# A change to a kernel

A Trainium2 kernel in raw Bass. Each change is traced through the code before it is run; then its result is given, and at the end why.

## The inputs

The reference program's inputs, by name, type and shape:

~~~text
x: float32 [64, 64, 128]
ctx_1024: float32 [64, 64, 128]
L0_attn_Wq: float32 [128, 1024]
L0_attn_Wk: float32 [128, 1024]
L0_attn_Wv: float32 [128, 1024]
L0_attn_Wo: float32 [1024, 128]
L0_xattn_wq_w: float32 [128, 128]
L0_xattn_wq_b: float32 [128]
L0_xattn_wk_w: float32 [128, 128]
L0_xattn_wk_b: float32 [128]
L0_xattn_wv_w: float32 [128, 128]
L0_xattn_wv_b: float32 [128]
L0_xattn_wo_w: float32 [128, 128]
L0_xattn_wo_b: float32 [128]
L0_ffn_router_w: float32 [8, 128]
L0_ffn_gate_w: float32 [8, 352, 128]
L0_ffn_up_w: float32 [8, 352, 128]
L0_ffn_down_w: float32 [8, 128, 352]
L1_attn_norm_in_w: float32 [128]
L1_attn_conv_w: float32 [128, 1, 4]
L1_attn_conv_b: float32 [128]
L1_attn_Wq: float32 [128, 512]
L1_attn_Wk: float32 [128, 512]
L1_attn_Wv: float32 [128, 512]
L1_attn_Wo: float32 [512, 128]
L1_attn_Wspike: float32 [128, 512]
L1_attn_Wau: float32 [128, 64]
L1_attn_bau: float32 [64]
L1_attn_Wad: float32 [64, 512]
L1_attn_bad: float32 [512]
L1_attn_alpha_spike: float32 [1, 8, 64]
L1_attn_Wbeta: float32 [128, 8]
L1_attn_bbeta: float32 [8]
L1_attn_beta_spike: float32 [1, 8, 64]
L1_attn_head_norm_w: float32 [8, 64]
L1_attn_Wu1: float32 [128, 64]
L1_attn_bu1: float32 [64]
L1_attn_Wu2: float32 [64, 128]
L1_attn_bu2: float32 [128]
L1_attn_ff_norm_w: float32 [128]
L1_attn_Wff1: float32 [128, 512]
L1_attn_Wff3: float32 [128, 512]
L1_attn_Wff2: float32 [512, 128]
L1_xattn_igate_kernel: float32 [384, 4]
L1_xattn_igate_bias: float32 [4]
L1_xattn_fgate_kernel: float32 [384, 4]
L1_xattn_fgate_bias: float32 [4]
L1_xattn_outnorm_scale: float32 [128]
L1_ffn_ln_g: float32 [128]
L1_ffn_ln_b: float32 [128]
L1_ffn_rW: float32 [128, 8]
L1_ffn_rb: float32 [8]
L1_ffn_W1: float32 [8, 128, 256]
L1_ffn_b1: float32 [8, 256]
L1_ffn_W2: float32 [8, 256, 128]
L1_ffn_b2: float32 [8, 128]
~~~

## The kernel

This version passes the check below. Parts that the changes do not touch are left out, as marked.

~~~python
from contextlib import ExitStack
import numpy as np
import concourse.bass as bass
from concourse import mybir
F32 = mybir.dt.float32
BF16 = mybir.dt.bfloat16
U8 = mybir.dt.uint8
I32 = mybir.dt.int32
ALU = mybir.AluOpType
ACT = mybir.ActivationFunctionType
AX = mybir.AxisListType.X
B, S, D = 64, 64, 128
GB = 8
NG = B // GB
T = GB * S
NP = GB // 2
NT_ALL = NG * T // 128
# ... lines 18 to 21 left out
TILES0 = (NT_ALL * 128 + E0 * 127) // 128
# ... lines 23 to 29 left out
SMALL = [("bq", 4), ("bk", 4), ("bv", 4), ("bo", 1), ("norm_in", 1), ("conv_w", 4), ("conv_b", 1), ("bau", 1),
         ("bad", HDP), ("asp", HDP), ("bbeta", HDP), ("headw", HDP), ("bu1", 1), ("bu2", 1), ("ffw", 1),
         ("outnorm", D), ("lng", 1), ("lnb", 1), ("rb", E1), ("b1", 2 * E1), ("rank8", 8),
# ... lines 33 to 41 left out
    def link(ins):
        count[0] += 1
        ins.then_inc(sem, 1)
        eng.wait_ge(sem, count[0])
    return link
def build(nc, x, ctxT, ctx_tok, small, const, cmask, cmaskT, lmask, sel, norm_sel, w_self, w_cross, w_moe0, w_delta, w_moe1, b2, out,):
    with ExitStack() as top:
        stage, runs = [""], [0]
        def sb(name, shape, dt=F32, ctx=top):
            return ctx.enter_context(nc.sbuf_tensor(f"{stage[0]}{name}", shape, dt))
        bank = [top.enter_context(nc.psum_tensor(f"bank{i}", [128, 512], F32)) for i in range(8)]
# ... lines 53 to 63 left out
        region = [sb(f"weights{i}_sb", [128, E0 * W_C]) for i in range(2)]
        wA = region[0][:, 0:4096].rearrange("p (i n) -> p i n", i=4)
        wB = region[0][:, 4096:6144].rearrange("p (i n) -> p i n", i=4)
        wC = region[1][:, :].rearrange("p (e n) -> p e n", e=E0)
# ... lines 68 to 82 stand in the diff
        xc = sb("centred", [128, T])
        sq = sb("squared", [128, T])
        rs = sb("rstd", [128, T])
        z = sb("normed", [128, T])
        def col(name, i=0, n=1, p=128):
            at, _ = SMALL_AT[name]
            return sm[0:p, at + i:at + i + n]
        MEAN, BLOCKSUM, IDENT = (cst[:, i, :] for i in range(3))
        with ExitStack() as ctx:
            loaded = ctx.enter_context(nc.semaphore("weights_loaded"))
            with nc.Block() as block:
                @block.sync
                def _(sp):
                    loads = [(sm[:, :], small), (cst[:, :, :], const), (self_[:, :, :], sel), (b2s[:, :], b2),
                             (lm[:, :, :], lmask), (nsel[:, :, :], norm_sel), (xc[:, :], cmask), (sq[:, :], cmaskT),
                             (wA[:, :, :], w_self)]
                    for dst, src in loads:
                        sp.dma_start(dst, src).then_inc(loaded, 16)
# ... lines 101 to 109 stand in the diff
                    v.tensor_copy(cm[:, :], xc[:, :])
                    v.tensor_copy(cmT[:, :], sq[:, :])
                    v.tensor_copy(identb[:, :], IDENT)
                    v.tensor_copy(selb[:, :, :], self_[:, :, :])
                    v.tensor_copy(lmi[:, :, :], lm[:, :, :])
            nc.all_engine_barrier(sems_to_clear=loaded)
        def run_stage(tag, names, body):
            runs[0] += 1
            stage[0] = f"{tag}{runs[0]}_"
            with ExitStack() as ctx:
                s = {n: ctx.enter_context(nc.semaphore(f"{stage[0]}{n}")) for n in names.split()}
                with nc.Block() as block:
                    body(ctx, s, block)
                numbers = [x.num for x in s.values()]
                nc.all_engine_barrier(sems_to_clear=range(min(numbers), max(numbers) + 1))
        LN = "ln_mean ln_centred ln_squared ln_var ln_std ln_rstd ln_out "
        HALVES = [slice(0, T // 2), slice(T // 2, T)]
# ... lines 127 to 129 left out
        def ln_pe(pe, s, src, n=1, rms=False):
            if not rms:
                for k, c in enumerate(HALVES):
                    pe.matmul(bank[MEAN_BANKS[k]][:, c], MEAN, src[:, c], start=True, stop=True).then_inc(s["ln_mean"], 1)
            for k, c in enumerate(HALVES):
                pe.wait_ge(s["ln_squared"], nth(n, k))
                pe.matmul(bank[VAR_BANKS[k]][:, c], MEAN, sq[:, c], start=True, stop=True).then_inc(s["ln_var"], 1)
        def ln_act(act, s, src=None, n=1, rms=False, eps=LN_EPS, then=None):
            act.preload_act_table(ACT.Sqrt)
            for k, c in enumerate(HALVES):
# ... lines 140 to 142 left out
            for k, c in enumerate(HALVES):
# ... lines 144 to 148 left out
        def ln_reciprocal(dve, s, n):
            for k, c in enumerate(HALVES):
                dve.wait_ge(s["ln_std"], nth(n, k))
                dve.reciprocal(rs[:, c], rs[:, c]).then_inc(s["ln_rstd"], 1)
        def ln_dve(dve, s, src, dst, n=1):
            for k, c in enumerate(HALVES):
                dve.wait_ge(s["ln_mean"], nth(n, k))
                dve.tensor_tensor(xc[:, c], src[:, c], bank[MEAN_BANKS[k]][:, c], ALU.subtract).then_inc(s["ln_centred"], 1)
            ln_reciprocal(dve, s, n)
            for k, c in enumerate(HALVES):
# ... lines 159 to 163 left out
        with nc.Block() as block:
            @block.vector
            def _(v):
                for eps, tile in eps_tiles.items():
                    v.memset(tile, eps)
        def attention(g, cross):
            NT = 4 if cross else 8
# ... lines 171 to 179 left out
            def body(ctx, s, block):
# ... lines 181 to 197 left out
                        val[:, m, c * 512:(c + 1) * 512], None
                if not cross:
                    @block.sync
# ... lines 201 to 209 stand in the diff
                    if not cross:
                        pe.wait_ge(s["x_in"], 32)
                    elif g == 0:
                        pe.wait_ge(cross_loaded, 16)
                    ln_pe(pe, s, xg[:, :])
                    pe.wait_ge(s["ln_out"], 1)
                    for j in range(n_proj):
                        if j >= 2:
                            pe.wait_ge(s["proj_evac_act" if j % 2 == 0 else "proj_evac_dve"], j // 2)
                        lhsT, rhs, _, _ = projection(j)
# ... lines 220 to 240 left out
                    def transposed(u):
# ... lines 242 to 244 left out
                        for i in range(4):
                            last = pe.transpose(bank[4 + u % 2][:, i * 128:(i + 1) * 128],
                                                p[:, u % 2, i * 128:(i + 1) * 128], IDENT)
                        last.then_inc(s["probs_t"], 1)
                    def values(u):
                        bp, half = divmod(u, 2)
                        pe.wait_ge(s["probs_t_evac"], u + 1)
                        if u >= 1:
                            pe.wait_ge(s["out_evac"], u)
# ... lines 254 to 271 left out
                    pe.wait_ge(s["out_evac"], NU + cross)
# ... lines 273 to 277 left out
                def _(act):
                    ln_act(act, s, then=ACT.Exp)
                    for j in range(0, n_proj, 2):
                        act.wait_ge(s["proj"], j + 1)
                        _, _, dst, bias = projection(j)
                        if cross and bias:
                            act.activation(dst, bank[0][:, :], ACT.Identity, bias=col(*bias)).then_inc(s["proj_evac_act"], 1)
                        else:
                            act.activation(dst, bank[0][:, :], ACT.Copy).then_inc(s["proj_evac_act"], 1)
                    def pt_evac(u):
                        act.wait_ge(s["probs_t"], u + 1)
                        if u >= 2:
                            act.wait_ge(s["attended"], u - 1)
                        act.activation(pT[:, u % 2, :], bank[4 + u % 2][:, :], ACT.Copy).then_inc(s["probs_t_evac"], 1)
                    for u in range(NU):
                        act.wait_ge(s["shifted"], u + 1)
                        act.activation(p[:, u % 2, :], p[:, u % 2, :], ACT.Exp, scale=float(scale)).then_inc(s["exp"], 1)
                        if u >= 1:
                            pt_evac(u - 1)
                    pt_evac(NU - 1)
                @block.vector
                def _(dve):
                    ln_dve(dve, s, xg[:, :], z[:, :])
                    for j in range(1, n_proj, 2):
                        dve.wait_ge(s["proj"], j + 1)
                        _, _, dst, bias = projection(j)
                        if cross and bias:
                            dve.tensor_scalar(dst, bank[1][:, :], col(*bias), None, ALU.add).then_inc(s["proj_evac_dve"], 1)
                        else:
                            dve.tensor_copy(dst, bank[1][:, :]).then_inc(s["proj_evac_dve"], 1)
                    def evac(u):
                        bp, half = divmod(u, 2)
                        dve.wait_ge(s["attended"], u + 1)
                        for b in range(2):
                            tok = (2 * bp + b) * S
                            if cross:
                                r = slice(64 * half, 64 * half + 64)
# ... lines 315 to 318 left out
                        last.then_inc(s["out_evac"], 1)
                    def shift(u):
# ... lines 321 to 328 left out
                        dve.tensor_tensor(pr, ps, mx[:, i, :].unsqueeze(2).to_broadcast([128, 8, S]), ALU.subtract)\
                            .then_inc(s["shifted"], 1)
                    shift(0)
                    for u in range(NU):
# ... lines 333 to 337 left out
                        dve.tensor_reduce(sums[:, i, :], pr, AX, ALU.add).then_inc(s["sum"], 1)
# ... lines 339 to 343 left out
                    if cross:
                        dve.wait_ge(s["out_evac"], NU)
                        for m in range(NT):
                            last = dve.tensor_scalar(oT[:, m, :], oT[:, m, :], col("bv", m), None, ALU.add)
                        last.then_inc(s["out_evac"], 1)
                    dve.wait_ge(s["out"], 1)
                    if cross:
                        dve.scalar_tensor_tensor(xg[:, :], bank[0][:, :], col("bo"), xg[:, :], ALU.add, ALU.add)
                    else:
                        dve.tensor_tensor(xg[:, :], xg[:, :], bank[0][:, :], ALU.add)
                @block.gpsimd
                def _(pool):
                    for u in range(NU):
                        i = u % 2
                        pr = p[:, i, :].rearrange("p (h k) -> p h k", k=S)
                        pool.wait_ge(s["rsum"], u + 1)
                        pool.tensor_tensor(pr, pr, sums[:, i, :].unsqueeze(2).to_broadcast([128, 8, S]), ALU.mult)\
                            .then_inc(s["probs"], 1)
            run_stage("cross" if cross else "self", LN + "x_in proj proj_evac_act proj_evac_dve scores max shifted exp sum rsum probs probs_t "
# ... lines 363 to 374 stand in the diff
                lnv = sb("log_var", [128, NT], ctx=ctx)
                rstd = sb("rstd_tok", [128, NT], ctx=ctx)
                m1 = sb("best", [128, NT], ctx=ctx)
                oh = sb("one_hot", [128, E, NT], ctx=ctx)
                ohb = sb("one_hot_bf", [128, E, NT], BF16, ctx=ctx)
                rank = sb("rank", [128, E, NT], ctx=ctx)
                incl = sb("tile_prefix", [128, E, NT], ctx=ctx)
                keep = sb("keep", [128, E, NT], ctx=ctx)
                slotf = sb("slot_f", [128, E, NT], ctx=ctx)
                slot_sum = sb("slot_sum", [128, NT], ctx=ctx)
                slot = sb("slot", [128, NT], I32, ctx=ctx)
                cnt_i = sb("count_i", [128, E], I32, ctx=ctx)
                ntf = sb("tiles_f", [128, E], ctx=ctx)
# ... lines 388 to 444 stand in the diff
                        pe.wait_ge(s["z"], j + 1)
                        if j >= 2:
                            pe.wait_ge(s["z_t"], j - 1)
                        for i in range(4):
                            last = pe.transpose(bank[j % 2][:, i * 128:(i + 1) * 128], z_all[:, 4 * j + i, :], IDENT)
                        last.then_inc(s["z_t_ps"], 1)
                    def logits(j):
                        pe.wait_ge(s["z_t"], j + 1)
                        for i in range(4):
                            last = pe.matmul(bank[2][:, (4 * j + i) * E:(4 * j + i + 1) * E], zT[:, j % 2, i * 128:(i + 1) * 128],
                                             col("rw0", 0, E), start=True, stop=True, skip_group_check=True)
                        last.then_inc(s["logits"], 1)
                    to_z_t(0)
                    for j in range(NT // 4):
                        if j + 1 < NT // 4:
                            to_z_t(j + 1)
                        logits(j)
                    pe.wait_ge(s["one_hot"], 1)
                    pe.wait_ge(s["tri"], 1)
                    oh_cols = ohb[:, :, :].rearrange("p e i -> p (e i)")
# ... lines 465 to 470 stand in the diff
                    def fetch(t):
                        chosen[t] = pe.value_load(expert[0:1, t:t + 1], min_val=0, max_val=E - 1)
# ... lines 473 to 483 stand in the diff
                            pe.wait_ge(s["hidden"], t - 1)
                        pe.matmul(bank[2 + t % 2][:, 0:I0], zsT[:, t % 2, :], weights(t, 0, I0), start=True, stop=True)\
                            .then_inc(s["gate"], 1)
                        pe.matmul(bank[4 + t % 2][:, 0:I0], zsT[:, t % 2, :], weights(t, I0, 2 * I0), start=True, stop=True)\
                            .then_inc(s["gate_up"], 1)
                    def hidden_t(t):
# ... lines 490 to 492 left out
                        for c in range(3):
                            last = pe.transpose(bank[6][:, c * 128:(c + 1) * 128], h[:, t % 2, c * 128:(c + 1) * 128], IDENT)
                        last.then_inc(s["hidden_t_ps"], 1)
                    def down(t):
                        pe.wait_ge(s["hidden_t"], t + 1)
                        if t >= 1:
                            pe.wait_ge(s["out_evac"], t)
# ... lines 500 to 508 left out
                    for t in range(TL):
                        if t + 2 < TL:
                            fetch(t + 2)
                            to_z_sorted_t(t + 2)
                        if t + 1 < TL:
# ... lines 514 to 517 left out
                    down(TL - 1)
                @block.scalar
                def _(act):
                    act.preload_act_table_set("natural_log_exp_and_others")
                    for c in range(4):
                        k = slice(8 * c, 8 * c + 8)
                        act.wait_ge(s["moments"], c + 1)
                        act.activation(lnv[:, k], mv[:, k, 1], ACT.Ln, bias=eps_tiles[LN_EPS]).then_inc(s["log_var"], 1)
                        act.wait_ge(s["log_var"], c + 1)
                        act.activation(rstd[:, k], lnv[:, k], ACT.Exp, scale=-0.5).then_inc(s["rstd_guess"], 1)
                        if c >= 1:
                            for j in (2 * c - 2, 2 * c - 1):
                                act.wait_ge(s["z_t_ps"], j + 1)
                                if j >= 2:
                                    act.wait_ge(s["logits"], j - 1)
                                act.activation(zT[:, j % 2, :], bank[j % 2][:, :], ACT.Copy).then_inc(s["z_t"], 1)
                    for j in (6, 7):
                        act.wait_ge(s["z_t_ps"], j + 1)
                        act.wait_ge(s["logits"], j - 1)
                        act.activation(zT[:, j % 2, :], bank[j % 2][:, :], ACT.Copy).then_inc(s["z_t"], 1)
                    act.preload_act_table(ACT.Silu)
                    def hidden_t(t):
                        act.wait_ge(s["hidden_t_ps"], t + 1)
                        if t >= 2:
                            act.wait_ge(s["down"], t - 1)
                        act.activation(hT[:, t % 2, :], bank[6][:, 0:384], ACT.Copy).then_inc(s["hidden_t"], 1)
                    for t in range(TL):
                        act.wait_ge(s["gate"], t + 1)
                        if t >= 2:
                            act.wait_ge(s["hidden"], t - 1)
                        act.activation(sg[:, t % 2, :], bank[2 + t % 2][:, 0:I0], ACT.Silu).then_inc(s["silu"], 1)
                        if t >= 1:
                            hidden_t(t - 1)
                    hidden_t(TL - 1)
                @block.vector
                def _(dve):
                    link = link_of(dve, s["dve"])
                    def moments(c):
# ... lines 556 to 560 left out
                        last.then_inc(s["moments"], 1)
                    def normed(c):
                        dve.wait_ge(s["moments"], c + 1)
                        dve.wait_ge(s["rstd_guess"], c + 1)
                        k = slice(8 * c, 8 * c + 8)
                        link(dve.scalar_tensor_tensor(lnv[:, k], mv[:, k, 1], LN_EPS, rstd[:, k], ALU.add, ALU.mult))
                        link(dve.tensor_tensor(lnv[:, k], lnv[:, k], rstd[:, k], ALU.mult))
                        link(dve.tensor_scalar(lnv[:, k], lnv[:, k], -0.5, 1.5, ALU.mult, ALU.add))
                        link(dve.tensor_tensor(rstd[:, k], rstd[:, k], lnv[:, k], ALU.mult))
                        for i in range(8 * c, 8 * c + 8):
                            last = dve.tensor_scalar(z_all[:, i, :], x_all[:, i, :], mv[:, i, 0:1], rstd[:, i:i + 1],
                                                     ALU.subtract, ALU.mult)
                            if i % 4 == 3:
                                last.then_inc(s["z"], 1)
                    moments(0)
                    for c in range(4):
                        if c + 1 < 4:
# ... lines 578 to 585 stand in the diff
                        return t[:, :].unsqueeze(1).to_broadcast([128, E, NT])
                    def per_expert(t):
                        return t.unsqueeze(2).to_broadcast([128, E, NT])
                    link(dve.tensor_reduce(m1[:, :], lg, AX, ALU.max))
                    link(dve.tensor_tensor(oh[:, :, :], lg.rearrange("p i e -> p e i"), per_tile(m1), ALU.is_equal))
                    link(dve.tensor_tensor(rank[:, :, :], oh[:, :, :], per_expert(col("rank8", 0, E)), ALU.mult))
                    link(dve.tensor_reduce(m1[:, :], by_tile(rank[:, :, :]), AX, ALU.max))
                    dve.tensor_tensor(ohb[:, :, :], rank[:, :, :], per_tile(m1), ALU.is_equal).then_inc(s["one_hot"], 1)
                    dve.wait_ge(s["counts"], 1)
                    tot = bank[4][:, 0:E * NT]
                    link(dve.tensor_tensor_scan(incl[:, :, :].rearrange("p e i -> p (e i)"),
                                                keep[:, :, :].rearrange("p e i -> p (e i)"), tot, 0.0, ALU.mult, ALU.add))
                    link(dve.tensor_scalar(cnt_i[:, :], incl[:, :, NT - 1], 127.0, None, ALU.add))
                    link(dve.tensor_single_scalar(cnt_i[:, :], cnt_i[:, :], 7, ALU.logical_shift_right))
# ... lines 600 to 606 stand in the diff
                    link(dve.tensor_tensor(slotf[:, :, :], slotf[:, :, :],
                                           bank[3][:, 0:E * NT].rearrange("p (e i) -> p e i", e=E), ALU.add))
# ... lines 609 to 618 stand in the diff
                            dve.wait_ge(s["gate_up"], t - 1)
                        dve.tensor_copy(zsT[:, t % 2, :], bank[t % 2][:, 0:128]).then_inc(s["zs_t"], 1)
                    def hidden(t):
                        dve.wait_ge(s["silu"], t + 1)
                        dve.wait_ge(s["gate_up"], t + 1)
                        if t >= 2:
                            dve.wait_ge(s["hidden_t_ps"], t - 1)
                        dve.tensor_tensor(h[:, t % 2, 0:I0], sg[:, t % 2, :], bank[4 + t % 2][:, 0:I0], ALU.mult)\
# ... lines 627 to 635 stand in the diff
                        if t + 2 < TL:
                            zs_t(t + 2)
                        hidden(t)
                        if t >= 1:
                            out_rows(t - 1)
# ... lines 641 to 649 stand in the diff
                z2 = sb("z2", [128, T], ctx=ctx)
                p = sb("gate_probs", [128, 4, E1], ctx=ctx)
                rank = sb("rank", [128, 4, E1], ctx=ctx)
                oh = sb("one_hot", [128, 4, E1], ctx=ctx)
# ... lines 654 to 660 left out
                def bc(t):
                    return t[:, :].unsqueeze(2).to_broadcast([128, 4, E1])
                @block.tensor
                def _(pe):
# ... lines 665 to 667 left out
                    if g == 0:
                        pe.wait_ge(moe1_loaded, 16)
# ... lines 670 to 673 left out
                    last.then_inc(s["logits"], 1)
                    for k, (e, i) in enumerate(steps):
# ... lines 676 to 680 left out
                    for i in range(4):
                        last = pe.transpose(bank[3][0:E1, i * 128:(i + 1) * 128], p[:, i, :], IDENT)
# ... lines 683 to 690 left out
                    for k, (e, i) in enumerate(steps):
# ... lines 692 to 700 left out
                def _(act):
                    ln_act(act, s)
                    ln_act(act, s, n=2, then=ACT.Exp)
                    act.wait_ge(s["shifted"], 1)
                    act.activation(p[:, :, :], p[:, :, :], ACT.Exp).then_inc(s["exp"], 1)
                    act.preload_act_table(ACT.Gelu)
                    for k, (e, i) in enumerate(steps):
                        act.wait_ge(s["up"], k + 1)
                        act.activation(hid[:, k, :], bank[4 + k % 2][:, :], ACT.Gelu, bias=col("b1", 2 * e + i))\
                            .then_inc(s["gelu"], 1)
                @block.vector
                def _(dve):
# ... lines 713 to 717 left out
                    dve.tensor_scalar(z2[:, :], z2[:, :], col("lng"), col("lnb"), ALU.mult, ALU.add).then_inc(s["z2"], 1)
                    dve.wait_ge(s["logits"], 1)
                    lg = bank[2][:, 0:4 * E1].rearrange("p (i e) -> p i e", e=E1)
                    link(dve.tensor_tensor(p[:, :, :], lg, col("rb", 0, E1).unsqueeze(1).to_broadcast([128, 4, E1]), ALU.add))
                    link(dve.tensor_reduce(m1[:, :], p[:, :, :], AX, ALU.max))
                    dve.tensor_tensor(p[:, :, :], p[:, :, :], bc(m1), ALU.subtract).then_inc(s["shifted"], 1)
                    dve.wait_ge(s["exp"], 1)
                    link(dve.tensor_reduce(m1[:, :], p[:, :, :], AX, ALU.add))
# ... lines 726 to 728 left out
                    for r in range(2):
                        link(dve.tensor_reduce(m1[:, :], keep[:, :, :], AX, ALU.max))
                        link(dve.tensor_tensor(oh[:, :, :], keep[:, :, :], bc(m1), ALU.is_equal))
                        link(dve.tensor_tensor(rank[:, :, :], oh[:, :, :],
                                               col("rank8", 0, 8).unsqueeze(1).to_broadcast([128, 4, E1]), ALU.mult))
                        link(dve.tensor_reduce(m1[:, :], rank[:, :, :], AX, ALU.max))
                        link(dve.tensor_tensor(oh[:, :, :], rank[:, :, :], bc(m1), ALU.is_equal))
                        link(dve.scalar_tensor_tensor(keep[:, :, :], oh[:, :, :], -2.0, keep[:, :, :], ALU.mult, ALU.add))
                    link(dve.scalar_tensor_tensor(p[:, :, :], keep[:, :, :], 0.0, p[:, :, :], ALU.is_lt, ALU.mult))
                    link(dve.tensor_reduce(m1[:, :], p[:, :, :], AX, ALU.add))
# ... lines 739 to 743 left out
                    for k, (e, i) in enumerate(steps):
# ... lines 745 to 751 left out
                    link(dve.tensor_tensor(xg[:, :], xg[:, :], bank[7][:, :], ALU.add))
                    dve.tensor_tensor(xg[:, :], xg[:, :], z[:, :], ALU.add).then_inc(s["x_out"], 1)
            run_stage("moe1", LN + "z2 logits shifted exp weights weights_ps weights_t bcast up gelu hidden down dve x_out", body)
        def delta(g):
# ... lines 756 to 758 left out
            def body(ctx, s, block):
# ... lines 760 to 783 left out
                def level(l):
                    return lm[:, l, :].unsqueeze(1).to_broadcast([128, PB, 32])
# ... lines 786 to 789 left out
                def _(pe):
# ... lines 791 to 795 left out
                    for j in range(16):
                        kind, m = divmod(j, 4)
# ... lines 798 to 801 left out
                        if kind == 3:
                            pe.wait_ge(s["au"], 1)
                            lhsT, rhs = wD[0:64, 4, m * 128:(m + 1) * 128], au[:, :]
                        else:
                            lhsT, rhs = wD[:, (3, 0, 1)[kind], m * 128:(m + 1) * 128], h[:, :]
# ... lines 807 to 829 left out
                    for i, n in enumerate(NORM_ORDER):
# ... lines 831 to 839 left out
                    def per_quadrant(hp, out, cols, lhsT, rhs):
                        for u, b in units(hp):
                            for q in range(4):
                                r, t0 = slice(64 * (q // 2), 64 * (q // 2) + 64), b * S + 32 * (q % 2)
# ... lines 844 to 849 left out
                    def products(l):
                        for hp in range(HDP):
# ... lines 852 to 860 left out
                            else:
                                for u, b in units(hp):
                                    for par in range(2):
                                        r = slice(64 * par, 64 * par + 64)
# ... lines 865 to 868 left out
                    def blockwise(hp, at, lhsT, rhs):
                        for u, b in units(hp):
                            for q in range(4):
                                r = slice(32 * q, 32 * q + 32)
# ... lines 873 to 894 left out
                    for hp in range(HDP):
                        pe.wait_ge(s["joined"], hp + 1)
                        for u, b in units(hp):
                            for q in range(4):
                                r = slice(32 * q, 32 * q + 32)
# ... lines 900 to 956 left out
                def _(act):
# ... lines 958 to 964 left out
                    for j in range(4, 16):
                        kind, m = divmod(j, 4)
# ... lines 967 to 998 left out
                    act.wait_ge(s["zeros"], 1)
# ... lines 1000 to 1041 left out
                def _(pool):
                    pool.memset(hc[:, :, 0:3], 0.0).then_inc(s["pad"], 1)
                    def halves(t, c):
                        return t.rearrange("p (m two c) -> p m two c", two=2, c=c)
                    for l, c in enumerate(LEVELS):
                        for hp in range(HDP):
                            pool.wait_ge(s["products"], HDP * l + hp + 1)
                            pool.wait_ge(s["scaled_kq"], HDP * (l + 1) + hp + 1)
                            if l > 0:
                                pool.wait_ge(s["scaled_kr"], HDP * (l - 1) + hp + 1)
                            r_, a_ = halves(kr[:, hp, :], c), halves(al[:, hp, :], c)
                            pool.tensor_tensor(r_[:, :, 0, :], r_[:, :, 0, :],
                                               a_[:, :, 1, 0:1].to_broadcast([128, T // (2 * c), c]), ALU.mult)
                            pool.tensor_tensor(a_[:, :, 0, 0:1], a_[:, :, 0, 0:1], a_[:, :, 1, 0:1], ALU.mult)\
                                .then_inc(s["scaled_kr"], 1)
                    pool.wait_ge(s["products"], HDP * (len(LEVELS) + 1))
                    for par in range(2):
                        last = pool.memset(PT[64 * par + 32:64 * par + 64, :, 0:32], 0.0)
                    last.then_inc(s["zeros"], 1)
                @block.vector
                def _(dve):
# ... lines 1063 to 1091 left out
                    for j in range(HDP):
                        dve.tensor_scalar(spike[:, j, :], drive[:, j, :], 1.0, None, ALU.is_gt).then_inc(s["spikes"], 1)
# ... lines 1094 to 1197 left out
                    dve.tensor_tensor(h[:, :], h[:, :], z[:, :], ALU.add).then_inc(s["y2"], 1)
# ... lines 1199 to 1213 left out
        def mlstm(g):
            NB = NHX * NP
            isq = 1.0 / float(np.sqrt(np.float32(DHX)))
            def body(ctx, s, block):
# ... lines 1218 to 1234 left out
                def _(pe):
# ... lines 1236 to 1250 left out
                    pe.wait_ge(s["rows"], 1)
# ... lines 1252 to 1283 left out
                def _(pool):
                    pool.memset(keep_rows[:, :], 1.0)
                    pool.memset(drop_rows[:, :], 0.0).then_inc(s["rows_set"], 1)
                    pool.wait_ge(s["rows_set"], 1)
                    pool.memset(keep_rows[:, 0:T:S], 0.0)
                    pool.memset(drop_rows[:, 0:T:S], NEG).then_inc(s["rows_set"], 1)
                @block.scalar
                def _(act):
                    link = link_of(act, s["act"])
                    ln_act(act, s)
                    act.preload_act_table_set("natural_log_exp_and_others")
                    act.wait_ge(s["f"], 1)
                    link(act.activation(lf[:, :], f[:, :], ACT.Abs))
                    link(act.activation(lf[:, :], lf[:, :], ACT.Exp, scale=-1.0))
                    act.activation(lf[:, :], lf[:, :], ACT.Ln, bias=1.0).then_inc(s["log"], 1)
                    act.wait_ge(s["columns"], 1)
                    act.activation(em[:, :, :], bank[1][:, 0:NB].rearrange("p (b h) -> p b h", h=NHX), ACT.Exp)\
                        .then_inc(s["exp_max"], 1)
                    for half in range(2):
                        act.wait_ge(s["log_decay"], half + 1)
                        act.activation(dm[:, 2 * half:2 * half + 2, :, :], dm[:, 2 * half:2 * half + 2, :, :], ACT.Exp)\
                            .then_inc(s["decay"], 1)
                    act.wait_ge(s["head_var"], 1)
                    link(act.activation(st[:, :, :], st[:, :, :], ACT.Ln, bias=eps_tiles[LN_EPS], scale=1.0 / DHX))
                    act.activation(st[:, :, :], st[:, :, :], ACT.Exp, scale=-0.5).then_inc(s["head_std"], 1)
                @block.vector
                def _(dve):
# ... lines 1311 to 1315 left out
                    dve.tensor_scalar(f[:, :], bank[3][0:NHX, :], col("gfb", p=NHX), None, ALU.add).then_inc(s["f"], 1)
# ... lines 1317 to 1324 left out
                    dve.tensor_scalar(M[:, :], M[:, :], -1.0, None, ALU.mult).then_inc(s["rows"], 1)
# ... lines 1326 to 1360 left out
                    dve.tensor_reduce(st[:, :, :], hq[:, :, :, :], AX, ALU.add).then_inc(s["head_var"], 1)
# ... lines 1362 to 1371 left out
        def to_tokens(g):
            def body(ctx, s, block):
                @block.tensor
                def _(pe):
                    for i in range(4):
                        last = pe.transpose(bank[0][:, i * 128:(i + 1) * 128], xg[:, i * 128:(i + 1) * 128], IDENT)
                    last.then_inc(s["turned"], 1)
                @block.vector
                def _(dve):
                    dve.wait_ge(s["turned"], 1)
                    dve.tensor_copy(x_all[:, 4 * g:4 * g + 4, :], bank[0][:, :].rearrange("p (i d) -> p i d", d=128))
            run_stage("tok", "turned", body)
        def to_channels(g):
            def body(ctx, s, block):
                @block.sync
                def _(sp):
                    sp.dma_start(cg[:, :], ctxT[g, :, :]).then_inc(s["ctx_in"], 16)
                    sp.dma_start(ctk[:, :, :, :], ctx_tok[g, :, :, :, :]).then_inc(s["ctx_in"], 16)
                    if g == 0:
                        sp.dma_start(wF[:, :, :], w_moe1).then_inc(moe1_loaded, 16)
                    sp.wait_ge(s["ctx_in"], 32)
                @block.tensor
                def _(pe):
                    for i in range(4):
                        last = pe.transpose(bank[0][:, i * 128:(i + 1) * 128], x_all[:, 4 * g + i, :], IDENT)
                    last.then_inc(s["turned"], 1)
                @block.vector
                def _(dve):
                    dve.wait_ge(s["turned"], 1)
                    dve.tensor_copy(xg[:, :], bank[0][:, :])
# ... lines 1402 to 1407 left out
        for g in range(NG):
# ... lines 1409 to 1412 left out
            def store(ctx, s, block):
                @block.sync
                def _(sp):
                    sp.dma_start(out[g, :, :], xg[:, :]).then_inc(s["stored"], 16)
                    sp.wait_ge(s["stored"], 16)
            run_stage("store", "stored", store)
def _layouts(i):
    f = {k: np.asarray(v) for k, v in i.items()}
    one = lambda v: v.reshape(-1, 1)
    def rows(v):
# ... lines 1423 to 1486 left out
    w_delta = np.stack([f["L1_attn_Wq"], f["L1_attn_Wk"], wv, f["L1_attn_Wspike"], down(f["L1_attn_Wad"]), beta_rep,
                        bsp, in_rows(f["L1_attn_Wo"]), f["L1_attn_Wff1"], f["L1_attn_Wff3"], in_rows(f["L1_attn_Wff2"])],
                       axis=1)
# ... lines 1490 to 1511 left out
~~~

## The check

Each version is built for the chip and then run in the instruction-level simulator with its race detector on. The run must end, and the outputs must be finite and agree with the reference within bounds. A version can fail by a data race, a semaphore race, a deadlock, NaN or inf, wrong values, a read of memory that it has not written, or a refusal by the build. The simulator fills memory that was never written with NaN and refuses most reads of bytes that still belong to an earlier tile.

## Change 1, to the kernel above

~~~diff
--- before.py
+++ after.py
@@ -68,15 +68,13 @@
         wD = region[0][:, 0:11 * 512].rearrange("p (i n) -> p i n", i=11)
         wF = region[1][:, 0:E1 * 512].rearrange("p (e n) -> p e n", e=E1)
         x_all = sb("x_all", [128, NT_ALL, 128])
-        rows0 = nc.dram_tensor("moe0_rows", (TILES0 * 128, D), F32, kind="Internal").ap()
-        outs0 = nc.dram_tensor("moe0_outs", (TILES0 * 128, D), F32, kind="Internal").ap()
-        moe0_scattered = top.enter_context(nc.semaphore("moe0_scattered"))
-        moe0_gathered = [top.enter_context(nc.semaphore(f"moe0_gathered{c}")) for c in range(NT_ALL // 8)]
-        cross_loaded, moe0_loaded, delta_loaded, moe1_loaded, rows0_cleared = (
-            top.enter_context(nc.semaphore(n)) for n in
-            ("cross_loaded", "moe0_loaded", "delta_loaded", "moe1_loaded", "rows0_cleared"))
+        z_rows = nc.dram_tensor("z_rows", (NT_ALL * 128, D), F32, kind="Internal").ap()
+        outs0 = nc.dram_tensor("moe0_outs", (NT_ALL * 128 + 129, D), F32, kind="Internal").ap()
+        moe0_gathered = [top.enter_context(nc.semaphore(f"moe0_gathered{c}")) for c in range(8)]
+        moe0_scattered = [top.enter_context(nc.semaphore(f"moe0_scattered{c}")) for c in range(8)]
+        cross_loaded, moe0_loaded, delta_loaded, moe1_loaded = (
+            top.enter_context(nc.semaphore(n)) for n in ("cross_loaded", "moe0_loaded", "delta_loaded", "moe1_loaded"))
         b2s = sb("b2_sb", [8, 128])
-        zeros = sb("zeros", [128, 128])
         xg = sb("x_group", [128, T])
         cg = sb("ctx_group", [128, T])
         ctk = sb("ctx_tokens", [128, NP, NHX, DHX + 1])
@@ -101,9 +99,6 @@
                     sp.dma_start(wB[:, :, :], w_cross).then_inc(cross_loaded, 16)
                     sp.dma_start(wC[:, :, :], w_moe0).then_inc(moe0_loaded, 16)
                     sp.wait_ge(loaded, 16 * 9)
-                @block.gpsimd
-                def _(pool):
-                    pool.memset(zeros[:, :], 0.0)
                 @block.vector
                 def _(v):
                     v.wait_ge(loaded, 16 * 9)
@@ -201,9 +196,6 @@
                     def _(sp):
                         sp.dma_start(xg[:, :], x[g, :, :]).then_inc(s["x_in"], 16)
                         sp.dma_start(cg[:, :], ctxT[g, :, :]).then_inc(s["x_in"], 16)
-                        if g == 0:
-                            for t in range(TILES0):
-                                sp.dma_start(rows0[t * 128:(t + 1) * 128, :], zeros[:, :]).then_inc(rows0_cleared, 16)
                         sp.wait_ge(s["x_in"], 32)
                 @block.tensor
                 def _(pe):
@@ -363,12 +355,10 @@
                            "probs_t_evac attended out_evac out", body)
         def sparse_moe0():
             NT, E, TL = NT_ALL, E0, TILES0
-            CH = 8
-            chunks = [(a, min(a + CH, TL)) for a in range(0, TL, CH)]
-            stores = [(a, min(a + 4, TL)) for a in range(0, TL, 4)]
+            RING, LAG = 8, 4
             def body(ctx, s, block):
                 z_all = sb("z_all", [128, NT, 128], ctx=ctx)
-                zs = sb("z_sorted", [128, TL, 128], ctx=ctx)
+                zs = sb("z_sorted", [128, RING, 128], ctx=ctx)
                 zT = sb("z_t", [128, 2, T], ctx=ctx)
                 st = sb("bn_stats", [128, NT, 6], ctx=ctx)
                 mv = sb("moments", [128, NT, 2], ctx=ctx)
@@ -388,57 +378,74 @@
                 ones8 = sb("ones8", [128, E], ctx=ctx)
                 ends = sb("ends", [128, E], ctx=ctx)
                 starts = sb("starts", [128, E], ctx=ctx)
-                tri_i = sb("tri_i", [128, 128], I32, ctx=ctx)
+                seq_i = sb("sequence_i", [128, 128], I32, ctx=ctx)
+                seq = sb("sequence", [128, 128], ctx=ctx)
+                seq_b = sb("sequence_bf", [128, 128], BF16, ctx=ctx)
+                ids_i = sb("token_id_i", [128, NT], I32, ctx=ctx)
+                ids = sb("token_id", [128, NT], ctx=ctx)
+                spare = sb("spare_row", [128, 1], ctx=ctx)
                 trib = sb("tri_bf", [128, 128], BF16, ctx=ctx)
                 oneb = sb("ones_bf", [128, 128], BF16, ctx=ctx)
-                tile_i = sb("tile_i", [1, TL], I32, ctx=ctx)
-                tile_f = sb("tile_f", [1, TL], ctx=ctx)
                 past = sb("past", [1, TL, E], ctx=ctx)
                 expert_f = sb("expert_f", [1, TL], ctx=ctx)
                 expert = sb("expert", [1, TL], I32, ctx=ctx)
+                part_i = sb("slot_part_i", [128, 2, NT], I32, ctx=ctx)
+                part = sb("slot_part", [128, 2, NT], ctx=ctx)
+                at_pos = sb("at_position", [128, 4, 128], ctx=ctx)
+                at_tile = sb("at_tile", [128, 4, TL], ctx=ctx)
+                row = sb("row", [128, TL], ctx=ctx)
+                row_free = sb("row_free", [128, TL], ctx=ctx)
+                take = sb("take_row", [128, TL], I32, ctx=ctx)
+                put = sb("put_row", [128, TL], I32, ctx=ctx)
                 zsT = sb("z_sorted_t", [128, 2, 128], ctx=ctx)
                 sg = sb("silu_gate", [128, 2, I0], ctx=ctx)
                 h = sb("hidden", [128, 2, 384], ctx=ctx)
                 hT = sb("hidden_t", [128, 2, 384], ctx=ctx)
-                ys = sb("out_rows", [128, 8, 128], ctx=ctx)
+                ys = sb("out_rows", [128, RING, 128], ctx=ctx)
                 yb = z_all
-                row_tiles = rows0.rearrange("(t p) d -> p t d", p=128)
-                out_tiles = outs0.rearrange("(t p) d -> p t d", p=128)
-                loaded = [ctx.enter_context(nc.semaphore(f"moe0_rows_loaded{c}")) for c in range(len(chunks))]
-                stored = [ctx.enter_context(nc.semaphore(f"moe0_stored{k}")) for k in range(2)]
+                z_tiles = z_rows.rearrange("(t p) d -> p t d", p=128)
+                out_tiles = outs0[1:NT * 128 + 1, :].rearrange("(t p) d -> p t d", p=128)
+                returned = [ctx.enter_context(nc.semaphore(f"moe0_returned{c}")) for c in range(NT // 8)]
                 gathered, scattered = moe0_gathered, moe0_scattered
                 def by_tile(t):
                     return t.rearrange("p e i -> p i e")
                 @block.sync
                 def _(sp):
                     sp.dma_start(wD[:, :, :], w_delta).then_inc(delta_loaded, 16)
-                    sp.wait_ge(scattered, 16 * NT)
-                    for c, (a, b) in enumerate(chunks):
-                        sp.dma_start(zs[:, a:b, :], row_tiles[:, a:b, :]).then_inc(loaded[c], 16)
-                    for a, b in stores:
-                        sp.wait_ge(s["out_evac"], b)
-                        sp.dma_start(out_tiles[:, a:b, :], ys[:, a % 8:a % 8 + b - a, :]).then_inc(stored[a // 4 % 2], 16)
+                    for c in range(NT // 4):
+                        sp.wait_ge(s["z"], c + 1)
+                        sp.dma_start(z_tiles[:, 4 * c:4 * c + 4, :], z_all[:, 4 * c:4 * c + 4, :]).then_inc(s["z_stored"], 16)
+                    for r in range(RING):
+                        sp.wait_ge(scattered[r], 16 * len(range(r, TL, RING)))
+                    for c in range(NT // 8):
+                        k = slice(8 * c, 8 * c + 8)
+                        sp.dma_start(yb[:, k, :], out_tiles[:, k, :]).then_inc(returned[c], 16)
                     sp.wait_ge(delta_loaded, 16)
                 @block.gpsimd
                 def _(pool):
-                    pool.iota(tri_i[:, :], [[1, 128]], base=0, channel_multiplier=-1)
-                    pool.iota(tile_i[:, :], [[1, TL]], base=0, channel_multiplier=0)
+                    pool.iota(seq_i[:, :], [[1, 128]], base=0, channel_multiplier=0)
+                    pool.iota(ids_i[:, :], [[128, NT]], base=1, channel_multiplier=1)
                     pool.memset(oneb[:, :], 1.0)
                     pool.memset(ones8[:, :], 1.0)
                     pool.memset(keep[:, :, 1:NT], 1.0)
                     pool.memset(keep[:, :, 0:1], 0.0)
                     pool.memset(h[:, :, I0:384], 0.0).then_inc(s["constants"], 1)
-                    pool.wait_ge(rows0_cleared, 16 * TILES0)
-                    pool.wait_ge(s["slots"], 1)
-                    for i in range(NT):
-                        pool.indirect_dma_start(rows0[:, :], bass.IndirectOffsetOnAxis(ap=slot[:, i:i + 1], axis=0),
-                                                z_all[:, i, :], None).then_inc(scattered, 16)
-                    for k in range(2):
-                        pool.wait_ge(stored[k], 16 * len(stores[k::2]))
-                    for i in range(NT):
-                        pool.indirect_dma_start(yb[:, i, :], None, outs0[:, :],
-                                                bass.IndirectOffsetOnAxis(ap=slot[:, i:i + 1], axis=0))\
-                            .then_inc(gathered[i // 8], 16)
+                    pool.wait_ge(s["z_stored"], 16 * (NT // 4))
+                    pool.wait_ge(s["rows"], 1)
+                    def scatter(t):
+                        pool.wait_ge(s["out_evac"], t + 1)
+                        pool.indirect_dma_start(outs0[:, :], bass.IndirectOffsetOnAxis(ap=put[:, t:t + 1], axis=0),
+                                                ys[:, t % RING, :], None).then_inc(scattered[t % RING], 16)
+                    for t in range(TL):
+                        if t >= RING:
+                            pool.wait_ge(s["zs_t_ps"], t - RING + 1)
+                        pool.indirect_dma_start(zs[:, t % RING, :], None, z_rows[:, :],
+                                                bass.IndirectOffsetOnAxis(ap=take[:, t:t + 1], axis=0))\
+                            .then_inc(gathered[t % RING], 16)
+                        if t >= LAG:
+                            scatter(t - LAG)
+                    for t in range(TL - LAG, TL):
+                        scatter(t)
                 @block.tensor
                 def _(pe):
                     def to_z_t(j):
@@ -465,6 +472,10 @@
                     pe.matmul(bank[3][:, 0:E * NT], trib[:, :], oh_cols, start=True, stop=True, skip_group_check=True)
                     pe.matmul(bank[4][:, 0:E * NT], oneb[:, :], oh_cols, start=True, stop=True, skip_group_check=True)\
                         .then_inc(s["counts"], 1)
+                    for i in range(NT):
+                        pe.wait_ge(s["placed"], i + 1)
+                        pe.matmul(bank[5][:, 0:TL], at_pos[:, i % 4, :], at_tile[:, i % 4, :], start=i == 0, stop=i == NT - 1)\
+                            .then_inc(s["listed"], 1)
                     pe.wait_ge(s["experts"], 1)
                     pe.wait_ge(moe0_loaded, 16)
                     chosen = {}
@@ -473,11 +484,11 @@
                     def weights(t, a, b):
                         return wC[:, bass.ds(chosen[t], 1), a:b].rearrange("p o n -> p (o n)")
                     def to_z_sorted_t(t):
-                        pe.wait_ge(loaded[t // CH], 16)
+                        pe.wait_ge(gathered[t % RING], 16 * (t // RING + 1))
                         if t >= 2:
                             pe.wait_ge(s["gate_up"], t - 1)
                             pe.wait_ge(s["zs_t"], t - 1)
-                        pe.transpose(bank[t % 2][:, 0:128], zs[:, t, :], IDENT).then_inc(s["zs_t_ps"], 1)
+                        pe.transpose(bank[t % 2][:, 0:128], zs[:, t % RING, :], IDENT).then_inc(s["zs_t_ps"], 1)
                     def gate_up(t):
                         pe.wait_ge(s["zs_t"], t + 1)
                         if t >= 2:
@@ -578,8 +589,10 @@
                             moments(c + 1)
                         normed(c)
                     dve.wait_ge(s["constants"], 1)
-                    dve.tensor_scalar(trib[:, :], tri_i[:, :], 0.0, None, ALU.is_gt).then_inc(s["tri"], 1)
-                    link(dve.tensor_copy(tile_f[:, :], tile_i[:, :]))
+                    dve.tensor_copy(seq[:, :], seq_i[:, :])
+                    link(dve.tensor_copy(ids[:, :], ids_i[:, :]))
+                    dve.tensor_scalar(trib[:, :], seq[:, :], ids[:, 0:1], 0.0, ALU.subtract, ALU.is_ge).then_inc(s["tri"], 1)
+                    link(dve.tensor_scalar(spare[:, :], ids[:, 0:1], float(NT * 128), None, ALU.add))
                     dve.wait_ge(s["logits"], NT // 4)
                     lg = bank[2][:, 0:NT * E].rearrange("p (i e) -> p i e", e=E)
                     def per_tile(t):
@@ -600,7 +613,7 @@
                     link(dve.tensor_copy(ntf[:, :], cnt_i[:, :]))
                     link(dve.tensor_tensor_scan(ends[:, :], ones8[:, :], ntf[:, :], 0.0, ALU.mult, ALU.add))
                     dve.tensor_tensor(past[:, :, :], ends[0:1, :].unsqueeze(1).to_broadcast([1, TL, E]),
-                                      tile_f[:, :].unsqueeze(2).to_broadcast([1, TL, E]), ALU.is_le)
+                                      seq[0:1, 0:TL].unsqueeze(2).to_broadcast([1, TL, E]), ALU.is_le)
                     link(dve.tensor_tensor(starts[:, :], ends[:, :], ntf[:, :], ALU.subtract))
                     link(dve.tensor_scalar(starts[:, :], starts[:, :], 128.0, None, ALU.mult))
                     link(dve.tensor_tensor(slotf[:, :, :], incl[:, :, :], tot.rearrange("p (e i) -> p e i", e=E), ALU.subtract))
@@ -609,10 +622,24 @@
                     link(dve.tensor_tensor(slotf[:, :, :], slotf[:, :, :], per_expert(starts[:, :]), ALU.add))
                     link(dve.tensor_tensor(slotf[:, :, :], slotf[:, :, :], ohb[:, :, :], ALU.mult))
                     link(dve.tensor_reduce(slot_sum[:, :], by_tile(slotf[:, :, :]), AX, ALU.add))
-                    dve.tensor_copy(slot[:, :], slot_sum[:, :]).then_inc(s["slots"], 1)
+                    link(dve.tensor_copy(slot[:, :], slot_sum[:, :]))
+                    dve.tensor_single_scalar(part_i[:, 0, :], slot[:, :], 127, ALU.bitwise_and)
+                    link(dve.tensor_single_scalar(part_i[:, 1, :], slot[:, :], 7, ALU.logical_shift_right))
+                    link(dve.tensor_copy(part[:, :, :], part_i[:, :, :]))
+                    for i in range(NT):
+                        if i >= 4:
+                            dve.wait_ge(s["listed"], i - 3)
+                        dve.tensor_scalar(at_pos[:, i % 4, :], seq[:, :], part[:, 0, i:i + 1], None, ALU.is_equal)
+                        dve.tensor_scalar(at_tile[:, i % 4, :], seq[:, 0:TL], part[:, 1, i:i + 1], ids[:, i:i + 1],
+                                          ALU.is_equal, ALU.mult).then_inc(s["placed"], 1)
                     link(dve.tensor_reduce(expert_f[:, :], past[:, :, :], AX, ALU.add))
                     link(dve.tensor_scalar(expert_f[:, :], expert_f[:, :], float(E - 1), None, ALU.min))
                     dve.tensor_copy(expert[:, :], expert_f[:, :]).then_inc(s["experts"], 1)
+                    dve.wait_ge(s["listed"], NT)
+                    link(dve.tensor_copy(row[:, :], bank[5][:, 0:TL]))
+                    link(dve.tensor_scalar(row_free[:, :], row[:, :], 0.0, spare[:, :], ALU.is_equal, ALU.mult))
+                    dve.tensor_tensor(put[:, :], row[:, :], row_free[:, :], ALU.add)
+                    dve.tensor_scalar(take[:, :], row[:, :], -1.0, 0.0, ALU.add, ALU.max).then_inc(s["rows"], 1)
                     def zs_t(t):
                         dve.wait_ge(s["zs_t_ps"], t + 1)
                         if t >= 2:
@@ -627,9 +654,9 @@
                             .then_inc(s["hidden"], 1)
                     def out_rows(t):
                         dve.wait_ge(s["down"], t + 1)
-                        if t >= 8:
-                            dve.wait_ge(stored[t // 4 % 2], 16 * (t // 8))
-                        dve.tensor_copy(ys[:, t % 8, :], bank[7][:, 0:128]).then_inc(s["out_evac"], 1)
+                        if t >= RING:
+                            dve.wait_ge(scattered[t % RING], 16 * (t // RING))
+                        dve.tensor_copy(ys[:, t % RING, :], bank[7][:, 0:128]).then_inc(s["out_evac"], 1)
                     zs_t(0)
                     zs_t(1)
                     for t in range(TL):
@@ -641,9 +668,9 @@
                     out_rows(TL - 1)
                     for c in range(NT // 8):
                         k = slice(8 * c, 8 * c + 8)
-                        dve.wait_ge(gathered[c], 16 * 8)
+                        dve.wait_ge(returned[c], 16)
                         dve.tensor_tensor(x_all[:, k, :], x_all[:, k, :], yb[:, k, :], ALU.add)
-            run_stage("moe0", "constants moments log_var rstd_guess z z_t_ps z_t logits one_hot tri counts slots experts "
+            run_stage("moe0", "constants moments log_var rstd_guess z z_t_ps z_stored z_t logits one_hot tri counts placed listed rows experts "
                       "zs_t_ps zs_t gate gate_up silu hidden hidden_t_ps hidden_t down out_evac dve", body)
         def moe1(g):
             def body(ctx, s, block):
~~~

### Trace

1. Hunks in order.
   - Top buffers: `rows0` becomes `z_rows` (4096 rows) and `outs0` has 4096+129 rows. There are eight `moe0_gathered` and eight `moe0_scattered` semaphores. `zeros` and `rows0_cleared` go.
   - Load block and self attention: the memset of `zeros` and the clearing DMAs go.
   - `sparse_moe0` buffers: `zs` shrinks to 8 slots, index tiles are added, and `returned` replaces `loaded` and `stored`.
   - sync: `z_all` goes to `z_rows`; after all scatters, `out_tiles` comes back into `yb`.
   - gpsimd: new iotas, a gather by `take` and a scatter by `put`.
   - PE: 32 accumulating matmuls into `bank[5]`, and a new wait in `to_z_sorted_t`.
   - DVE: `seq`, `ids`, `trib`, `part`, `at_pos`, `at_tile`, `row`, `put`, `take`, and the ring wait on `scattered`.
   - Stage names: `z_stored placed listed rows` in, `slots` out.

2. Sizes. NG = 8 and T = 512, so NT = 32. E0 stands in a left-out line; `col("rank8", 0, E)` allows at most 8. With E = 8, TL = (4096+1016)//128 = 39. `zs` falls from 39·512 = 19968 B to 4096 B. The new tiles add about 5 KiB, `at_pos` being 2048 B of it, so space shrinks.

3. Does the new triangle equal the old one? `ids[p,i]` = 1+128i+p. `trib` is `seq - ids[:, 0:1] >= 0`, so j−p−1 ≥ 0, which is j > p, as before. `seq` is unlinked, but the next copy on the same engine is linked, and that wait is reached only after the earlier copy in the strict FIFO. `past` uses `seq[0:1, 0:TL]` = 0..38, the values of the old `tile_f`.

4. Slot lists. `part` holds slot&127 and slot>>7, both linked before use. For token tile i, `at_pos` is one-hot over positions and `at_tile` is one-hot over tiles times the id. The matmul gives `bank[5][pos, tile]` = id, or 0 for an empty slot. Each sum has one nonzero term, at most 4096, so it stays an exact integer in fp32. `start=i == 0` opens the group, and the printed PE lines put no other matmul into bank 5 inside the loop.

5. Ring of four at i = 4: DVE waits `listed` ≥ 1, so matmul 0 has read slot 0. At i = 31 it waits for 28. PE waits `placed` ≥ i+1, which the second write of the pair increments. `experts` is incremented after this loop and PE waits for it after its own loop, so there is no cycle.

6. Could `gate_up(1)` overwrite bank 5 before `row` is copied? `gate_up(1)` needs a gather. Gathers follow `pool.wait_ge(s["rows"], 1)`, and `rows` is incremented after the linked copy of `bank[5]`. That orders it.

7. Index bounds. For an empty slot `row` = 0, `row_free` = `spare` = 4097+p, and `put` = 4097..4224, inside 4225 rows. A filled slot gives `put` = 1..4096. `take` = max(row−1, 0), at most 4095. An empty slot therefore reads token row 0, which is finite. Mixed immediate and [128,1] fp32 scalars suit VectorE, and I32 output from float input appears already in `cnt_i`.

8. Never-written reads. `z_rows` is filled by 8 DMAs after `z` ≥ c+1, and pool waits for the full 16·8. `out_tiles` views rows 1..4096, each written by its token's slot. Row 0 is not read.

9. Gather ring. Gather 8 waits `zs_t_ps` ≥ 1, so transpose 0 is done; gather 38 waits for 31. PE waits `gathered[t % RING]` ≥ 16·(t//8+1). For t = 0 that is 16, and the next increment of that semaphore comes from gather 8, issued only after transpose 0. No other increment can meet the wait.

10. Output ring. `out_rows(8)` waits `scattered[0]` ≥ 16, and scatter 0 follows `out_evac` ≥ 1. The final sync waits for TL = 39 are 5 increments of 16 for residues 0–6 and 4 for residue 7, which matches the scatters issued.

11. Deadlock by LAG? Before scatter(t−4), pool has issued gathers through t. `out_rows(t-4)` stands in DVE trip t−3, after `zs_t(t-1)`, so it needs gather t−1 only. `out_rows(8)` needs scatter 0, issued after gather 4. The last four scatters follow all gathers. The chain advances.

12. `yb = z_all`: the return DMA follows all `scattered` waits, which follow `z_stored` and the PE work, so the old readers are finished. `returned[c]` gets one DMA each and is waited at 16.

13. Stage clear. `returned` lies outside the names cleared, and keeps 16. Old names: 24, then five `loaded` and two `stored` (offsets 24–30 at TL = 39). New names: 27, then `returned` at 27–30. Every uncleared offset was uncleared before, so a later stage meets no new stale number under lowest-first allocation.

14. Do two scatters touch the same DRAM bytes? `spare` depends on the partition alone, so every empty slot at partition p, in any tile, targets row 4097+p. Within one scatter the rows are distinct. Across scatters they are not: partly filled last tiles of two experts share high positions, and any wholly empty trailing tiles each write all of 4097..4224. Unless every expert's count fits very specially, there are about 1016 empty slots over 128 rows, so repeats are unavoidable.

15. What orders those writes? scatter(t) waits only `out_evac` ≥ t+1. Through `out_rows`, that implies scatter(t−8) has completed, and says nothing of t−1. With trailing tiles 37 and 38 empty, scatter 37 goes on `scattered[5]` and scatter 38 on `scattered[6]`; no wait on `scattered[5]` stands between them. The Trainium skill's DMA page says that two DMAs through one engine and queue are not ordered in their writes, and that only the completion semaphore orders them. The removed design gave every token its own slot row, so its unordered scatters were disjoint.

16. Consequence: the dump rows are outside `out_tiles`, so no value depends on the winner. It is still a write after write to DRAM with nothing between. Whether the detector resolves indirect rows, or takes one queue as ordered, is not shown.

17. Forecast: index arithmetic, rings and banks close. The one open fault is the shared spare rows written by several in-flight scatters, which would be met as a data race late in the first moe0 stage. If the detector does not see it, the outputs should agree with the reference.

Verdict before the run: it fails with a data race (chance of passing: 50 in 100).

### Result

The version failed with a data race.

~~~text
RaceCondition: Single-core race (core 0)
WRITE(moe0_outs) without proper synchronization with prior op WRITE(moe0_outs) that updates moe0_scattered2 to 80, but this WRITE only waited on moe0_scattered2 >= 64. Both are SDMA packets (numbered per (queue, engine) ring, over the whole run, in the order their producers registered them): prior is packet #73 on SWDGE queue 0 (qPoolDynamic) engine 8; current is packet #74 on SWDGE queue 0 (qPoolDynamic) engine 8: same ring (engine 8), but no packet from #73 up to (not including) #74 carries DMB or WB, and a bit on the later packet itself orders nothing before it. Remedy: DMB or WB on the ear [cut]
Prior Instruction I-10766 :  PL DMACopy out=[dt.float32@moe0_outs_set:[[128, 4225], [1, 128]]] in=[dt.float32@moe025_out_rows_set+256:[[1024, 128], [1, 128]], dt.int32@moe025_put_row_set+34:[[39, 128], [1, 1]], R[Pool_last_index_10764]] queue=qPoolDynamic mode=Copy oob_is_err=True cce_op=AluOpType.bypass single_packet=False ant_dge_precooked=False  update:S[moe0_scattered2]+=16
Current Instruction I-10770 :  PL DMACopy out=[dt.float32@moe0_outs_set:[[128, 4225], [1, 128]]] in=[dt.float32@moe025_out_rows_set+384:[[1024, 128], [1, 128]], dt.int32@moe025_put_row_set+35:[[39, 128], [1, 1]], R[Pool_last_index_10768]] queue=qPoolDynamic mode=Copy oob_is_err=True cce_op=AluOpType.bypass single_packet=False ant_dge_precooked=False  update:S[moe0_scattered3]+=16
~~~

## Trying a fix

Steps 14 and 15 found this. The uncut part pairs `put` columns 34 and 35: scatter 34 takes `moe0_scattered2` to 80, while scatter 35 is only ordered after 64, scatter 26's count. Each tile's empty slots need spare rows of their own, which keeps the scatters pipelined.

~~~diff
--- before.py
+++ after.py
@@ -70,5 +70,5 @@
         x_all = sb("x_all", [128, NT_ALL, 128])
         z_rows = nc.dram_tensor("z_rows", (NT_ALL * 128, D), F32, kind="Internal").ap()
-        outs0 = nc.dram_tensor("moe0_outs", (NT_ALL * 128 + 129, D), F32, kind="Internal").ap()
+        outs0 = nc.dram_tensor("moe0_outs", ((NT_ALL + TILES0) * 128 + 1, D), F32, kind="Internal").ap()
         moe0_gathered = [top.enter_context(nc.semaphore(f"moe0_gathered{c}")) for c in range(8)]
         moe0_scattered = [top.enter_context(nc.semaphore(f"moe0_scattered{c}")) for c in range(8)]
@@ -638,5 +638,6 @@
                     dve.wait_ge(s["listed"], NT)
                     link(dve.tensor_copy(row[:, :], bank[5][:, 0:TL]))
-                    link(dve.tensor_scalar(row_free[:, :], row[:, :], 0.0, spare[:, :], ALU.is_equal, ALU.mult))
+                    link(dve.tensor_scalar(row_free[:, :], seq[:, 0:TL], 128.0, spare[:, :], ALU.mult, ALU.add))
+                    link(dve.scalar_tensor_tensor(row_free[:, :], row[:, :], 0.0, row_free[:, :], ALU.is_equal, ALU.mult))
                     dve.tensor_tensor(put[:, :], row[:, :], row_free[:, :], ALU.add)
                     dve.tensor_scalar(take[:, :], row[:, :], -1.0, 0.0, ALU.add, ALU.max).then_inc(s["rows"], 1)
~~~

An empty slot now goes to row 4097+p+128t, distinct for every tile and position, so all scatters are disjoint, as the original unordered scatters into `rows0` were. At TL = 39 the last index is 9088 in 9089 rows, exact in fp32. The extra linked operation adds no SBUF tile, and `out_tiles` keeps its range. The remaining risk is a second fault in the return or in a later stage, which this run never reached. Chance of passing: 86 in 100.

The patched version passed the check.

The run confirms that disjoint spare rows cure the race, and the check met no second fault behind it; the patched version was not run on a chip. The scatters stay unordered, so no order is added. The patch gives up DRAM space, `outs0` growing from 4225 to 9089 rows at TL = 39, and spends one more linked operation. The printed lines show no other place to mend: the gathers may repeat row 0, since they only read it.

## Why change 1 failed

The deciding rule comes from the message, and the DMA page of the Trainium skill agrees: being on the same ring does not order two writes. Before the change, no order protected the scatters either. Each token had a slot row of its own in `rows0`, and empty slots were never scattered, so the writes were disjoint.

On a chip (not run) the outputs should not suffer: `out_tiles` reads rows 1 to 4096 only, so whichever write lands last is never read.

The trace in hindsight. The forecast was right. Steps 14 and 15 decided it.

Step 14 is false in "about 1016 empty slots": 39·128 − 4096 = 896. Repeats over 128 rows remain unavoidable whatever the experts' counts, so its "Unless" clause is not needed.

Step 15 chose 37 and 38 as an example; the reported pair falls under the same rule.

The results settle step 16's doubts. One queue is not taken as ordering two writes, and rows are resolved, since the patched version keeps the same unordered scatters to distinct rows. Why no earlier pair was reported is not shown.

Step 2 assumed E = 8, since the line that sets `E0` is left out; the printed width 39 of `put` fits it. Step 13 rested on a guess about allocation order.

To carry over. When padding entries of several in-flight indirect scatters are sent to dump rows, check that the dump index differs per scatter as well as per partition, or that a completion wait separates the scatters; rows that nobody reads still count as a race to the checker.
